# A change to a kernel

A Trainium2 kernel in raw Bass. Each change is traced through the code before it is run; then its result is given, and at the end why.

## The inputs

The reference program's inputs, by name, type and shape:

~~~text
x: float32 [64, 128, 128]
ctx_1024: float32 [64, 77, 128]
fside_BxSxS2_0: float32 [64, 128, 77]
mask_BxSxS2_ff0: float32 [64, 128, 77]
L0_attn_w_qkv: float32 [384, 128]
L0_attn_w_swiglu: float32 [256, 128]
L0_attn_w_out: float32 [128, 128]
L0_xattn_Wq: float32 [128, 128]
L0_xattn_bq: float32 [128]
L0_xattn_Wk: float32 [128, 128]
L0_xattn_bk: float32 [128]
L0_xattn_Wv: float32 [128, 128]
L0_xattn_bv: float32 [128]
L0_xattn_Wo: float32 [128, 128]
L0_xattn_bo: float32 [128]
L0_ffn_router_w: float32 [8, 128]
L0_ffn_expert_bias: float32 [8]
L0_ffn_w1: float32 [8, 256, 128]
L0_ffn_w3: float32 [8, 256, 128]
L0_ffn_w2: float32 [8, 128, 256]
L0_ffn_sw1: float32 [2, 256, 128]
L0_ffn_sw3: float32 [2, 256, 128]
L0_ffn_sw2: float32 [2, 128, 256]
L1_attn_W_in: float32 [128, 512]
L1_attn_b_in: float32 [512]
L1_attn_conv_w: float32 [256, 1, 4]
L1_attn_conv_b: float32 [256]
L1_attn_x_proj_w: float32 [256, 48]
L1_attn_dt_proj_w: float32 [16, 256]
L1_attn_dt_bias: float32 [256]
L1_attn_A_log: float32 [256, 16]
L1_attn_D_param: float32 [256]
L1_attn_W_out: float32 [256, 128]
L1_attn_b_out: float32 [128]
L1_xattn_Wq: float32 [128, 1024]
L1_xattn_bq: float32 [1024]
L1_xattn_Wk: float32 [128, 1024]
L1_xattn_bk: float32 [1024]
L1_xattn_Wv: float32 [128, 1024]
L1_xattn_bv: float32 [1024]
L1_xattn_Wo: float32 [1024, 128]
L1_xattn_bo: float32 [128]
L1_xattn_ln_gamma: float32 [128]
L1_xattn_ln_beta: float32 [128]
L1_ffn_w_gate: float32 [512, 128]
L1_ffn_w_up: float32 [512, 128]
L1_ffn_w_down: float32 [128, 512]
~~~

## The kernel

This version passes the check below. Parts that the changes do not touch are left out, as marked.

~~~python
from contextlib import ExitStack
import numpy as np
import concourse.bass as bass
from concourse import mybir
F32 = mybir.dt.float32
BF16 = mybir.dt.bfloat16
U32 = mybir.dt.uint32
ALU = mybir.AluOpType
ACT = mybir.ActivationFunctionType
AX = mybir.AxisListType
ds = bass.ds
B, T, D = 64, 128, 128
S2 = 77
GB = 4
NG = B // GB
GT = GB * T
ROW = D + 2
REGION = B * T
ET = 256
LONGEST = B * T // ET
TILES = 2 * B * T // ET + 7
FILL_ROWS = 16
# ... lines 23 to 29 left out
        self.sem = sem
        self.per_pass = per_pass
    def at(self, done, k):
        return done * self.per_pass + k
def behind(i, n):
    return not isinstance(i, int) or i >= n
def clear_spent(core, sp):
    for signal in core.spent:
        sp.sem_clear(signal.sem)
class Core:
    to_whole = 1.5 * 2.0 ** 23
    def __init__(self, nc, ctx, ins, out):
        self.nc, self.ctx, self.ins, self.out = nc, ctx, ins, out
        self.spent, self.spent_ctx = [], ExitStack()
        self.own, self.own_ctx = [], ExitStack()
    def sb(self, name, shape, dt=F32):
        return self.ctx.enter_context(self.nc.sbuf_tensor(name, shape, dt))
    def next_signals(self):
        self.spent_ctx.close()
        self.spent, self.spent_ctx = self.own, self.own_ctx
        self.own, self.own_ctx = [], ExitStack()
    def lasting(self, name, per_pass):
        return Signal(self.ctx.enter_context(self.nc.semaphore(name)), per_pass)
    def sig(self, name, per_pass=1):
        self.own.append(Signal(self.own_ctx.enter_context(self.nc.semaphore(name)), per_pass))
        return self.own[-1]
def setup(core):
    nc = core.nc
    with nc.Block() as block:
        @block.sync
        def _(sp):
            for phase in "a":
                for name in WEIGHTS[phase]:
                    sp.dma_start(core.w[name][:], core.ins[name]).then_inc(core.landed[phase].sem, 16)
        @block.scalar
        def _(act):
            for g in range(EARLY):
                act.dma_start(core.x[:, g * GB:(g + 1) * GB, :],
                              core.ins["x"][g * GB:(g + 1) * GB, :, :].rearrange("b t d -> t b d")
                              ).then_inc(core.x_early[g].sem, 16)
        @block.gpsimd
        def _(pool):
            nc.gpsimd.memset(core.fill[:, :, 0:D], 0.0)
            nc.gpsimd.memset(core.fill[:, :, D], NO_ROW)
            nc.gpsimd.memset(core.fill[:, :, D + 1], 0.0)
            nc.gpsimd.memset(core.minus_half[:, :], -0.5)
            nc.gpsimd.memset(core.euler[:, :], float(np.e))
            nc.gpsimd.memset(core.ln_eps[:, :], LN_EPS)
            nc.gpsimd.memset(core.rms_eps[:, 0:GB], 4 * RMS_EPS)
            nc.gpsimd.memset(core.rms_eps[:, GB:2 * GB], RMS_EPS)
# ... lines 80 to 113 left out
def phase_aft(core):
    nc = core.nc
    x = core.x
    with ExitStack() as ctx:
        def sb(name, shape, dt=F32):
            return ctx.enter_context(nc.sbuf_tensor(name, shape, dt))
        def ps(name, shape, dt=F32):
            return ctx.enter_context(nc.psum_tensor(name, shape, dt))
# ... lines 122 to 186 left out
        block = ctx.enter_context(nc.Block())
        @block.sync
        def _(sp):
# ... lines 190 to 195 left out
            for phase in "bmsc":
                for name in WEIGHTS[phase]:
                    sp.dma_start(core.w[name][:], core.ins[name]).then_inc(core.landed[phase].sem, 16)
            for n in range(FILLS):
                own = slice(n * 128 * FILL_ROWS, (n + 1) * 128 * FILL_ROWS)
                sp.dma_start(core.rows_dram[own, :].rearrange("(p r) d -> p (r d)", r=FILL_ROWS),
                             core.fill[:, :, :].rearrange("p r d -> p (r d)")).then_inc(core.filled.sem, 16)
            clear_spent(core, sp)
            sp.wait_ge(core.landed["b"].sem, core.landed["b"].value)
# ... lines 205 to 244 left out
        def _(act):
            def square_x(g):
                if g < EARLY:
                    act.wait_ge(core.x_early[g].sem, core.x_early[g].value)
# ... lines 249 to 381 left out
        def _(pe):
            def turn_x(g):
# ... lines 384 to 388 left out
                for j in range(GB):
                    last = nc.tensor.transpose(turn_ps[:, j * 128:(j + 1) * 128], xn[:, j, :], core.ident[:, :])
# ... lines 391 to 412 left out
            def sum_w(g):
# ... lines 414 to 416 left out
                nc.tensor.matmul(wsum_ps[:, :], core.upper[:, :],
                                 w_kv[:, 0, :, :].rearrange("p a b -> p (a b)"),
                                 start=True, stop=True).then_inc(wsum_ready.sem, 1)
            def sum_kv(g):
# ... lines 421 to 423 left out
                nc.tensor.matmul(kvsum_ps[:, :], core.upper[:, :],
                                 w_kv[:, 1, :, :].rearrange("p a b -> p (a b)"),
                                 start=True, stop=True).then_inc(kvsum_ready.sem, 1)
            def turn_y(g):
                pe.wait_ge(y_steps.sem, y_steps.at(g, 3))
                pe.wait_ge(xnT_ready.sem, xnT_ready.at(min(g + 2, NG - 1), 1))
                for j in range(GB):
                    last = nc.tensor.transpose(turn_ps[:, j * 128:(j + 1) * 128],
                                               y[:, j * 128:(j + 1) * 128], core.ident[:, :])
# ... lines 433 to 469 left out
            pe.wait_ge(core.landed["a"].sem, core.landed["a"].value)
            over_periods(step)
def phase_cross0(core):
# ... lines 473 to 476 left out
    slots, v_slots = 5, 6
    with ExitStack() as ctx:
        def sb(name, shape, dt=F32):
            return ctx.enter_context(nc.sbuf_tensor(name, shape, dt))
        def ps(name, shape, dt=F32):
            return ctx.enter_context(nc.psum_tensor(name, shape, dt))
# ... lines 483 to 536 left out
        block = ctx.enter_context(nc.Block())
        @block.sync
        def _(sp):
            def load(i, s):
# ... lines 541 to 548 left out
                for n, name in enumerate(("fside", "mask")):
# ... lines 550 to 553 left out
            clear_spent(core, sp)
            sp.wait_ge(core.landed["m"].sem, core.landed["m"].value)
            sp.wait_ge(core.filled.sem, core.filled.value)
# ... lines 557 to 699 left out
        def _(pe):
            def turn_x(i, s):
# ... lines 702 to 704 left out
                nc.tensor.transpose(xT_ps, xs[:, s, :], core.ident[:, :]).then_inc(x_turned.sem, 1)
# ... lines 706 to 712 left out
            def score(i, s):
# ... lines 714 to 719 left out
                for r in range(quads):
                    rows = slice(32 * r, 32 * r + 32)
                    last = nc.tensor.matmul(s_ps[:, r, 0:per * S2], qT[rows, s, :],
                                            k_own[rows, s, :, :].rearrange("p j s -> p (j s)"),
                                            start=True, stop=True)
                last.then_inc(scored.sem, 1)
            def turn_p(i, s, j):
# ... lines 727 to 732 left out
                for r in range(quads):
                    last = nc.tensor.transpose(turn_ps[0:S2, j % 2, r * 128:(r + 1) * 128],
                                               p[:, s, per * r + j, :], core.ident[:, :])
# ... lines 736 to 756 left out
            def step(i, s):
                if on(i, 5):
                    turn_x(i + 5, s)
                if on(i, 0):
                    turn_p(i, s, 0)
                    turn_p(i, s, 1)
                if on(i, 5):
                    project(i + 5, s)
                if on(i, -1):
                    project_out(i - 1, (s - 1) % slots)
                if on(i, 0):
                    mix(i, s, 0)
                    turn_p(i, s, 2)
                    mix(i, s, 1)
                    turn_p(i, s, 3)
                if on(i, 4):
                    score(i + 4, (s + 4) % slots)
                if on(i, 0):
# ... lines 775 to 788 stand in the diff
    slots = 5
    with ExitStack() as ctx:
        def sb(name, shape, dt=F32):
            return ctx.enter_context(nc.sbuf_tensor(name, shape, dt))
        def ps(name, shape, dt=F32):
            return ctx.enter_context(nc.psum_tensor(name, shape, dt))
        core.next_signals()
        def sig(name, per_pass=1):
            return core.sig(name, per_pass)
        ones = sb("m_ones", [128, 128])
        which = sb("m_which", [128, top_k, GB * routed])
        shift = sb("m_shift", [128, B])
        xs = sb("m_xs", [128, slots, top_k, GB, ROW])
        xT = sb("m_xT", [128, 2, GT])
        logits = sb("m_logits", [128, GB, routed])
        above = sb("m_above", [128, GB, routed, routed])
        tied = sb("m_tied", [128, GB, routed, routed])
        rank = sb("m_rank", [128, GB, routed])
# ... lines 807 to 810 left out
        mine = sb("m_mine", [128, top_k, GB, routed])
# ... lines 812 to 815 left out
        picked = sb("m_picked", [128, top_k, GB, routed])
        position = sb("m_position", [128, top_k * GB])
        index = sb("m_index", [128, slots, top_k * GB], U32)
# ... lines 819 to 825 left out
        passed = sb("m_passed", [128, TILES, routed])
        passed_tiles = sb("m_passed_tiles", [128, TILES, routed])
        owner = sb("m_owner", [128, TILES])
        start = sb("m_start", [128, TILES])
        g_ps = ps("m_g_ps", [128, 2, GT])
        u_ps = ps("m_u_ps", [128, 2, GT])
        o_ps = ps("m_o_ps", [128, 2, GT])
        turn_ps = ps("m_turn_ps", [128, GT])
        small_ps = ps("m_small_ps", [128, GT])
        r_ps = small_ps[:, 0:GB * routed].rearrange("p (b e) -> p b e", b=GB)
        before_ps = small_ps[:, 64:64 + GB * routed]
        count_ps = small_ps[:, 128:128 + routed]
        constants = sig("m_constants", 3)
        shifted = sig("m_shifted", 2)
        x_normed = sig("m_x_normed")
        x_doubled = sig("m_x_doubled")
        ids_set = sig("m_ids_set")
        x_turned = sig("m_x_turned")
        xT_ready = sig("m_xT_ready")
        routed_ready = sig("m_routed_ready")
        route_steps = sig("m_route_steps", 15)
        powered = sig("m_powered")
# ... lines 848 to 863 stand in the diff
        @block.gpsimd
        def _(pool):
            def set_ids(g):
                if g >= slots:
                    all_scattered(pool, g - slots)
                nc.gpsimd.tensor_copy(xs[:, g % slots, :, :, D], core.w["m_ids"][:, :, g * GB:(g + 1) * GB]
                                      ).then_inc(ids_set.sem, 1)
            def power(g):
                pool.wait_ge(route_steps.sem, route_steps.at(g, 10))
                nc.gpsimd.tensor_tensor(gap[:, :], core.euler[:, 0:GB], gap[:, :], ALU.pow).then_inc(powered.sem, 1)
            def scatter(g):
                pool.wait_ge(x_doubled.sem, x_doubled.at(g, 1))
                pool.wait_ge(ids_set.sem, ids_set.at(g, 1))
                pool.wait_ge(route_steps.sem, route_steps.at(g, 15))
                pool.wait_ge(place_steps.sem, place_steps.at(g, 4))
                for k in range(top_k):
                    for j in range(GB):
                        n = k * GB + j
                        nc.gpsimd.indirect_dma_start(
                            core.rows_dram[:, :], bass.IndirectOffsetOnAxis(index[:, g % slots, n:n + 1], 0),
                            xs[:, g % slots, k, j, :], None).then_inc(scattered[g % slots].sem, 16)
# ... lines 885 to 901 left out
        def _(act):
            def normalise(g):
                if g >= slots:
                    act.wait_ge(left.sem, left.at(g - slots, 1))
# ... lines 906 to 944 left out
        def _(dve):
# ... lines 946 to 966 left out
            def choose(g):
# ... lines 968 to 973 left out
                nc.vector.tensor_scalar(chosen[:, :, :], rank[:, :, :], float(top_k), None, ALU.is_lt)
                nc.vector.tensor_tensor(mine[:, :, :, :].rearrange("p k b e -> p k (b e)"),
                                        rank[:, :, :].rearrange("p b e -> p (b e)").unsqueeze(1).broadcast_to(
                                            [128, top_k, GB * routed]),
# ... lines 978 to 998 left out
            def position_rows(g):
# ... lines 1000 to 1004 left out
                nc.vector.tensor_tensor(picked[:, :, :, :].rearrange("p k b e -> p k (b e)"),
                                        mine[:, :, :, :].rearrange("p k b e -> p k (b e)"),
                                        place_at[:, :, :].rearrange("p b e -> p (b e)").unsqueeze(1).broadcast_to(
                                            [128, top_k, GB * routed]), ALU.mult).then_inc(place_steps.sem, 1)
# ... lines 1009 to 1021 left out
            def leave_group(g):
                dve.wait_ge(downed.sem, downed.at(g, 1))
                nc.vector.tensor_tensor(x[:, g * GB:(g + 1) * GB, :], xs[:, g % slots, 0, :, 0:D],
                                        o_ps[:, g % 2, :].rearrange("p (b d) -> p b d", b=GB),
                                        ALU.add).then_inc(left.sem, 1)
            def make_table():
# ... lines 1028 to 1030 left out
                by_expert = [128, TILES, routed]
# ... lines 1032 to 1041 left out
                                             ALU.add).then_inc(table_steps.sem, 1)
                step(4)
                nc.vector.tensor_tensor(passed[:, :, :], tiles_end[:, :].unsqueeze(1).broadcast_to(by_expert),
                                        t_of.unsqueeze(2).broadcast_to(by_expert),
                                        ALU.is_le).then_inc(table_steps.sem, 1)
                step(5)
                nc.vector.tensor_tensor(passed_tiles[:, :, :], passed[:, :, :],
                                        tiles[:, :].unsqueeze(1).broadcast_to(by_expert), ALU.mult)
                nc.vector.tensor_reduce(owner[:, :], passed[:, :, :], AX.X, ALU.add).then_inc(table_steps.sem, 1)
                step(6)
                nc.vector.tensor_reduce(start[:, :], passed_tiles[:, :, :], AX.X, ALU.add)
                nc.vector.tensor_scalar(table[1][:, :], owner[:, :], float(routed - 1), None,
                                        ALU.min).then_inc(table_steps.sem, 1)
                step(7)
                nc.vector.tensor_tensor(start[:, :], t_of, start[:, :], ALU.subtract)
                nc.vector.tensor_scalar(owner[:, :], owner[:, :], float(REGION // ET), None,
                                        ALU.mult).then_inc(table_steps.sem, 1)
                step(8)
# ... lines 1060 to 1066 stand in the diff
            dve.wait_ge(constants.sem, constants.at(0, 1))
            for g in range(NG):
                compare(g)
                hidden(g, 0)
                choose(g)
                hidden(g, 1)
                if g >= 1:
                    leave_group(g - 1)
                position_rows(g)
                hidden(g, 2)
                weigh(g)
                hidden(g, 3)
            make_table()
            leave_group(NG - 1)
        @block.tensor
        def _(pe):
            def turn_x(g):
                pe.wait_ge(x_normed.sem, x_normed.at(g, 1))
                if g >= 1:
                    pe.wait_ge(xT_ready.sem, xT_ready.at(g - 1, 1))
                for j in range(GB):
                    last = nc.tensor.transpose(turn_ps[:, j * 128:(j + 1) * 128], xs[:, g % slots, 0, j, 0:D],
                                               core.ident[:, :])
                last.then_inc(x_turned.sem, 1)
            def router(g):
                pe.wait_ge(xT_ready.sem, xT_ready.at(g, 1))
                if g >= 1:
                    pe.wait_ge(place_steps.sem, place_steps.at(g - 1, 1))
                for j in range(GB):
                    last = nc.tensor.matmul(r_ps[:, j, :], xT[:, g % 2, j * 128:(j + 1) * 128],
                                            core.w["m_router"][:, :], start=True, stop=True)
                last.then_inc(routed_ready.sem, 1)
            def count_all():
                pe.wait_ge(route_steps.sem, route_steps.at(NG - 1, 12))
                pe.wait_ge(place_steps.sem, place_steps.at(NG - 1, 1))
                nc.tensor.matmul(count_ps, ones[:, :], chosen_sum[:, NG % 2, 0, :], start=True,
                                 stop=True).then_inc(counted.sem, 1)
            def place(g):
                pe.wait_ge(route_steps.sem, route_steps.at(g, 12))
                nc.tensor.matmul(before_ps, core.upper[:, :], chosen[:, :, :].rearrange("p b e -> p (b e)"),
                                 start=True, stop=False)
                nc.tensor.matmul(before_ps, ones[:, :], chosen_sum[:, g % 2, :, :].rearrange("p b e -> p (b e)"),
                                 start=False, stop=True).then_inc(placed.sem, 1)
# ... lines 1110 to 1118 left out
            def down(g):
                pe.wait_ge(h_ready.sem, h_ready.at(g, shared_units))
                if g >= 2:
                    pe.wait_ge(left.sem, left.at(g - 2, 1))
                for j in range(GB):
                    for n in range(shared_units):
                        last = nc.tensor.matmul(o_ps[:, g % 2, j * 128:(j + 1) * 128],
                                                h[:, g % 2, n, j * 128:(j + 1) * 128], core.w["m_w2"][:, n, :],
                                                start=(n == 0), stop=(n == shared_units - 1))
                last.then_inc(downed.sem, 1)
            pe.wait_ge(constants.sem, constants.at(0, 1))
            turn_x(0)
            router(0)
            for g in range(NG):
                up(g, 0)
                up(g, 1)
                if g >= 1:
                    down(g - 1)
                if g + 1 < NG:
                    turn_x(g + 1)
                place(g)
                up(g, 2)
                if g + 1 < NG:
                    router(g + 1)
# ... lines 1143 to 1149 stand in the diff
    with ExitStack() as ctx:
        def sb(name, shape, dt=F32):
            return ctx.enter_context(nc.sbuf_tensor(name, shape, dt))
        def ps(name, shape, dt=F32):
            return ctx.enter_context(nc.psum_tensor(name, shape, dt))
        core.next_signals()
        def sig(name, per_pass=1):
            return core.sig(name, per_pass)
        xg = sb("e_xg", [128, x_slots, lots, ROW])
        w = sb("e_w", [128, w_slots, 3 * halves, 128])
        xT = sb("e_xT", [128, 2, ET])
        silu = sb("e_silu", [128, 2, halves * ET])
        h = sb("e_h", [128, 2, halves, ET])
        y = sb("e_y", [128, y_slots, lots, D])
        index = sb("e_index", [128, y_slots, lots], U32)
        g_ps = ps("e_g_ps", [128, 2, halves * ET])
        u_ps = ps("e_u_ps", [128, 2, halves * ET])
        o_ps = ps("e_o_ps", [128, 2, 512])
        turn_ps = ps("e_turn_ps", [128, 2, 512])
        x_in = [sig(f"e_x_in{n}", 16) for n in range(x_slots)]
        w_in = [sig(f"e_w_in{n}", 16) for n in range(w_slots)]
        x_turned = sig("e_x_turned")
        xT_ready = sig("e_xT_ready")
        g_ready = sig("e_g_ready")
        u_ready = sig("e_u_ready")
        silu_ready = sig("e_silu_ready")
        h_ready = sig("e_h_ready")
        downed = sig("e_downed")
        indexed = sig("e_indexed")
# ... lines 1179 to 1190 stand in the diff
                first = sp.value_load(table[0][0:1, t:t + 1], min_val=0, max_val=8 * REGION)
                if t >= x_slots:
                    sp.wait_ge(x_turned.sem, x_turned.at(t - x_slots, 1))
                    sp.wait_ge(y_ready.sem, y_ready.at(t - x_slots, 1))
                    sp.wait_ge(x_in[t % x_slots].sem, x_in[t % x_slots].at(t // x_slots, 0))
                sp.dma_start(xg[:, t % x_slots, :, :],
                             core.rows_dram[ds(first, ET), :].rearrange("(b p) d -> p b d", b=lots)
                             ).then_inc(x_in[t % x_slots].sem, 16)
            def load_w(t):
                owner = sp.value_load(table[1][0:1, t:t + 1], min_val=0, max_val=7)
                if t >= w_slots:
                    sp.wait_ge(downed.sem, downed.at(t - w_slots, 1))
                    sp.wait_ge(w_in[t % w_slots].sem, w_in[t % w_slots].at(t // w_slots, 0))
# ... lines 1204 to 1218 stand in the diff
                pool.wait_ge(indexed.sem, indexed.at(t, 1))
                pool.wait_ge(y_ready.sem, y_ready.at(t, 1))
                for j in range(lots):
                    nc.gpsimd.indirect_dma_start(
                        y_dram[:, :], bass.IndirectOffsetOnAxis(index[:, t % y_slots, j:j + 1], 0),
                        y[:, t % y_slots, j, :], None, bounds_check=2 * B * T - 1,
                        oob_is_err=False).then_inc(scattered[t % y_slots].sem, 16)
            for t in range(TILES - y_slots, TILES):
                all_scattered(pool, t)
        @block.scalar
        def _(act):
            def copy_xT(t):
                act.wait_ge(x_turned.sem, x_turned.at(t, 1))
                if t >= 2:
                    act.wait_ge(u_ready.sem, u_ready.at(t - 2, 1))
                nc.scalar.activation(xT[:, t % 2, :], turn_ps[:, t % 2, 0:ET], ACT.Copy).then_inc(xT_ready.sem, 1)
            def open_gate(t):
# ... lines 1236 to 1241 left out
            for t in range(TILES):
                open_gate(t)
                if t + 2 < TILES:
                    copy_xT(t + 2)
            act.wait_ge(core.landed["s"].sem, core.landed["s"].value)
            nc.scalar.activation(core.decay_rate[:, :, :], core.w["s_A_log"][:, :, :], ACT.Exp).then_inc(rates.sem, 1)
        @block.vector
        def _(dve):
            def take_index(t):
                landed(dve, x_in, t)
                if t >= y_slots:
                    all_scattered(dve, t - y_slots)
                nc.vector.tensor_copy(index[:, t % y_slots, :], xg[:, t % x_slots, :, D]).then_inc(indexed.sem, 1)
# ... lines 1255 to 1261 left out
            def weigh(t):
                dve.wait_ge(downed.sem, downed.at(t, 1))
                for j in range(lots):
                    last = nc.vector.tensor_scalar(y[:, t % y_slots, j, :], o_ps[:, t % 2, j * D:(j + 1) * D],
                                                   xg[:, t % x_slots, j, D + 1:D + 2], None, ALU.mult)
                last.then_inc(y_ready.sem, 1)
            for t in range(TILES):
# ... lines 1269 to 1272 left out
            weigh(TILES - 1)
            dve.wait_ge(core.landed["s"].sem, core.landed["s"].value)
# ... lines 1275 to 1290 left out
            nc.vector.tensor_tensor(core.skip_w[:, :, :], core.ident[:, :].unsqueeze(1).broadcast_to([128, halves, 128]),
# ... lines 1292 to 1297 left out
        def _(pe):
            def turn_x(t):
                landed(pe, x_in, t)
                if t >= 2:
                    pe.wait_ge(xT_ready.sem, xT_ready.at(t - 2, 1))
                for j in range(lots):
                    last = nc.tensor.transpose(turn_ps[:, t % 2, j * 128:(j + 1) * 128], xg[:, t % x_slots, j, 0:D],
                                               core.ident[:, :])
                last.then_inc(x_turned.sem, 1)
            def up(t):
                pe.wait_ge(xT_ready.sem, xT_ready.at(t, 1))
                landed(pe, w_in, t)
# ... lines 1310 to 1315 left out
                for n in range(halves):
                    value = nc.tensor.matmul(u_ps[:, t % 2, n * ET:(n + 1) * ET], w[:, t % w_slots, halves + n, :],
                                             xT[:, t % 2, :], start=True, stop=True)
                value.then_inc(u_ready.sem, 1)
            def down(t):
                pe.wait_ge(h_ready.sem, h_ready.at(t, 1))
                if t >= 2:
                    pe.wait_ge(y_ready.sem, y_ready.at(t - 2, 1))
                for j in range(lots):
                    for n in range(halves):
                        last = nc.tensor.matmul(o_ps[:, t % 2, j * D:(j + 1) * D],
                                                h[:, t % 2, n, j * 128:(j + 1) * 128],
                                                w[:, t % w_slots, 2 * halves + n, :],
                                                start=(n == 0), stop=(n == halves - 1))
                last.then_inc(downed.sem, 1)
            turn_x(0)
            turn_x(1)
            for t in range(TILES):
                up(t)
                if t + 2 < TILES:
                    turn_x(t + 2)
# ... lines 1337 to 1343 stand in the diff
    deep = 4
    chunks = 4
    per_chunk = states // chunks
    rows_bc, rows_dt = slice(0, 2 * states), slice(2 * states, 2 * states + rank)
    rows_all = 2 * states + rank
    aside = (3, 7, 13)
    inline = [n for n in range(states) if n not in aside]
    drives = 3
    def turn_of(g, n):
        return g * len(inline) + inline.index(n)
    def inline_upto(n):
        return len([k for k in inline if k < n])
    def aside_upto(n):
        return len([k for k in aside if k < n])
    with ExitStack() as ctx:
        def sb(name, shape, dt=F32):
            return ctx.enter_context(nc.sbuf_tensor(name, shape, dt))
        def ps(name, shape, dt=F32):
            return ctx.enter_context(nc.psum_tensor(name, shape, dt))
# ... lines 1363 to 1393 left out
        y_added = [[core.lasting(f"s_y_added{k}{n}", 16) for n in range(len(added))] for k in range(2)]
# ... lines 1395 to 1448 left out
        lots = -(-B * S2 // 128)
# ... lines 1450 to 1453 left out
        core.vp_dram = nc.dram_tensor("c_vp_scratch", [B * S2, 16 * 128], F32, kind="Internal").ap()
        lot_in = [sig(f"s_lot_in{n}", 16) for n in range(lot_slots)]
        core.lot_out = [sig(f"s_lot_out{n}", 16) for n in range(stages)]
# ... lines 1457 to 1463 left out
                return [(n + 0.5, bank, n + 2.5) for n in range(7, states) for bank in range(2)]
            return [(n + 0.5, bank, n + 2.5) for n in range(states) for bank in range(2) if (n <= 13, n >= 4)[bank]]
        lot_at = [(g, n, bank, g + taken // states, taken % states)
                  for g in range(NG) for n, bank, taken in slots_of(g)]
        def made_at(g, n):
            return [unit for unit, lot in enumerate(lot_at) if lot[0:2] == (g, n)]
        def taken_at(g, first, stop):
            return [unit for unit, lot in enumerate(lot_at) if lot[3] == g and first <= lot[4] < stop]
        def bank_of(unit):
            return lot_at[unit][2]
        def lot_width(j):
            return min(128, B * S2 - 128 * j)
        one_part = sb("s_one_part", [128, 8])
        spread_bv = drive[:, 0, :, :].rearrange("p h (b t) -> p (h b) t", t=128)
        wqk, wvo = core.w["c_wqk"], core.w["c_wvo"]
        fold_blocks = 8
        def head_rows(h):
# ... lines 1481 to 1487 stand in the diff
                for k in range(2):
                    first = k * B * T + g * GT
                    sp.dma_start(read[:, g, k, :].rearrange("p (b d) -> p b d", b=GB),
                                 core.y_dram[first:first + GT, :].rearrange("(b p) d -> p b d", b=GB)
                                 ).then_inc(y_in[k][g].sem, 16)
            def store_rows(g):
                sp.wait_ge(proj_copied.sem, proj_copied.at(g, 1))
                sp.dma_start(bc_dram[ds(g, 1), :, :].rearrange("a n t -> (a n) t"), bc_rows[:, :]
                             ).then_inc(bc_stored.sem, 16)
                sp.wait_ge(bc_stored.sem, bc_stored.at(g, 16))
            def load_b(g, c):
                if behind(g, 1):
                    sp.wait_ge(driven.sem, driven.at(g - 1, per_chunk * (c + 1)))
                    sp.wait_ge(b_in[c].sem, b_in[c].at(g, 0))
                own = slice(per_chunk * c, per_chunk * (c + 1))
                sp.dma_start(b_sb[:, own, :].rearrange("p n t -> p (n t)"),
                             bc_dram[ds(g, 1), own, :].rearrange("a n t -> a (n t)").broadcast_to(
                                 [128, per_chunk * GT])).then_inc(b_in[c].sem, 16)
            def load_c(g, c):
                slot = c_in[c % 2]
                if c >= 2:
                    sp.wait_ge(read_out.sem, read_out.at(g, 2 * inline_upto(per_chunk * (c - 1))))
                    sp.wait_ge(aside_read.sem, aside_read.at(g, aside_upto(per_chunk * (c - 1))))
                elif behind(g, 1):
                    sp.wait_ge(read_out.sem, read_out.at(g - 1, 2 * inline_upto(per_chunk * (c + 3))))
                    sp.wait_ge(aside_read.sem, aside_read.at(g - 1, aside_upto(per_chunk * (c + 3))))
                if c >= 2 or behind(g, 1):
                    sp.wait_ge(slot.sem, slot.at(g, 16 * (c // 2)))
                own = slice(states + per_chunk * c, states + per_chunk * (c + 1))
# ... lines 1517 to 1522 stand in the diff
            load_b(0, 0)
            load_c(0, 0)
            load_b(0, 1)
            load_c(0, 1)
            load_b(0, 2)
            load_b(0, 3)
            def load_lot(j):
                slot = lot_in[j % lot_slots]
                if j >= lot_slots:
                    sp.wait_ge(lot_made.sem, lot_made.at(parts * (j - lot_slots) + parts - 1, 1))
                    sp.wait_ge(slot.sem, slot.at(j // lot_slots, 0))
                sp.dma_start(lotT[:, j % lot_slots, 0:lot_width(j)],
                             core.ins["ctxT"].rearrange("p a s -> p (a s)")[:, 128 * j:128 * j + lot_width(j)]
                             ).then_inc(slot.sem, 16)
            def store_lots(g, first, stop):
                for unit in taken_at(g, first, stop):
                    j, n = unit // parts, unit % parts
# ... lines 1540 to 1542 left out
                    if n == parts - 1 and j + lot_slots < lots:
# ... lines 1544 to 1552 left out
                store_lots(g, 5, 8)
                if g + 1 < NG:
                    load_b(g + 1, 1)
                store_lots(g, 8, 10)
                load_c(g, 3)
                store_lots(g, 10, 12)
                if g + 1 < NG:
                    load_b(g + 1, 2)
                store_lots(g, 12, 13)
                if g + 1 < NG:
                    load_c(g + 1, 0)
                store_lots(g, 13, 16)
                if g + 1 < NG:
                    load_b(g + 1, 3)
                store_lots(g + 1, 0, 1)
                if g + 1 < NG:
                    load_c(g + 1, 1)
            store_lots(NG, 1, states)
# ... lines 1571 to 1576 stand in the diff
            pool.wait_ge(fold_begun.sem, fold_begun.at(0, 2))
            nc.gpsimd.tensor_tensor(centre[:, :], centre[:, :], core.ident[:, :], ALU.add).then_inc(fold_laid.sem, 1)
            nc.gpsimd.tensor_tensor(one_part[:, :], one_part[:, :], core.w["c_bq"][:, :],
                                    ALU.mult).then_inc(fold_laid.sem, 1)
            pool.wait_ge(fold_begun.sem, fold_begun.at(0, 3))
            nc.gpsimd.tensor_tensor(spread_bv, spread_bv,
                                    core.w["c_bv"][:, :].unsqueeze(2).broadcast_to([128, fold_blocks, 128]),
                                    ALU.mult).then_inc(fold_laid.sem, 1)
            nc.gpsimd.memset(xT[:, :, 0:taps - 1], 0.0).then_inc(cleared.sem, 1)
            nc.gpsimd.memset(dtT[:, :], 1.0).then_inc(cleared.sem, 1)
            def add_bo(g, s):
                pool.wait_ge(x_normed.sem, x_normed.at(g, 1))
                nc.gpsimd.tensor_tensor(x[:, ds(g * GB, GB), :], xs[:, :, :],
                                        core.w["s_bo"][:, :].unsqueeze(1).broadcast_to([128, GB, 128]),
                                        ALU.add).then_inc(bo_added.sem, 1)
            def fix_conv(g, s):
                pool.wait_ge(z_copied.sem, z_copied.at(g, halves))
                first = conv[:, :, :, 0:taps - 1]
# ... lines 1595 to 1634 left out
            def add_experts(n, k):
# ... lines 1636 to 1638 left out
                nc.gpsimd.dma_start(x[:, first:stop, :],
                                    core.y_dram[k * B * T + first * T:k * B * T + stop * T, :].rearrange(
# ... lines 1641 to 1669 left out
        def _(act):
# ... lines 1671 to 1674 left out
            def normalise(g, s):
                for n, batch in enumerate(batches):
# ... lines 1677 to 1984 left out
        def _(pe):
            def lot_gone(g, n, bank):
                before = [unit for unit, lot in enumerate(lot_at) if lot[0:2] < (g, n) and lot[2] == bank]
# ... lines 1988 to 2012 left out
            def turn(g, s):
# ... lines 2014 to 2017 left out
                for j in range(GB):
                    last = nc.tensor.transpose(f0_ps[:, j * 128:(j + 1) * 128], xs[:, j, :], core.ident[:, :])
# ... lines 2020 to 2067 left out
            def sum_state(g, s, n):
                r = turn_of(g, n)
                for m in range(halves):
                    pe.wait_ge(read_out.sem, read_out.at(0, 2 * r + m + 1))
                    last = nc.tensor.matmul(y_ps[:, m, :], core.ident[:, :], read[:, r % deep, m, :],
                                            start=False, stop=(n == states - 1))
                last.then_inc(summed.sem, 1)
            def sum_aside(g, n):
                k = g * len(aside) + aside.index(n)
                pe.wait_ge(aside_read.sem, aside_read.at(0, k + 1))
                for m in range(halves):
                    last = nc.tensor.matmul(y_ps[:, m, :], core.ident[:, :], state_aside[:, k % 2, m, :],
# ... lines 2080 to 2129 left out
            def fold_offset():
# ... lines 2131 to 2134 left out
                nc.tensor.matmul(f1_ps[:, 0:128], core.ident[:, :], core.w["c_bo"][:, :],
                                 start=False, stop=True).then_inc(offset_ready.sem, 1)
            def fold_bias():
                pe.wait_ge(query_taken.sem, query_taken.at(0, 2))
                for h in range(2 * fold_blocks):
                    b, rows = h // 2, head_rows(h)
                    last = nc.tensor.matmul(decay[:, h % 2, 1, b:b + 1], wqk[rows, b, :],
                                            core.w["c_bk"][rows, b:b + 1], start=True, stop=True)
                last.then_inc(bias_ready.sem, 1)
            def fold_keys(k):
# ... lines 2145 to 2147 left out
                for h in range(8 * k, 8 * k + 8):
                    b, rows = h // 2, head_rows(h)
                    last = nc.tensor.matmul(state[:, h % 2, 128 * (b % 4):128 * (b % 4 + 1)],
                                            wqk[rows, fold_blocks + b, :], wqk[rows, b, :], start=True, stop=True)
                last.then_inc(keys_ready.sem, 1)
            def fold_values(k):
                if k >= 1:
                    pe.wait_ge(values_taken.sem, values_taken.at(0, k))
                for h in range(8 * k, 8 * k + 8):
                    b, rows = h // 2, head_rows(h)
                    last = nc.tensor.matmul(y_ps[:, h % 2, 128 * (b % 4):128 * (b % 4 + 1)],
                                            wvo[rows, b, :], wvo[rows, fold_blocks + b, :], start=True, stop=True)
# ... lines 2160 to 2183 left out
def phase_cross1(core):
# ... lines 2185 to 2188 left out
    rows = heads * S2
    lumps = -(-rows // 128)
    last_lump = rows - 128 * (lumps - 1)
    begin, ahead_x, ahead_turn, ahead_k, ahead_v = 7, 5, 4, 7, 2
    p_slots, xT_slots, vp_slots = 2, 4, 3
    with ExitStack() as ctx:
        def sb(name, shape, dt=F32):
            return ctx.enter_context(nc.sbuf_tensor(name, shape, dt))
        def ps(name, shape, dt=F32):
            return ctx.enter_context(nc.psum_tensor(name, shape, dt))
# ... lines 2199 to 2278 left out
        block = ctx.enter_context(nc.Block())
        @block.sync
        def _(sp):
# ... lines 2282 to 2289 left out
            def load_values(i):
                stored = min(units, (((i + 1) * S2 - 1) // 128 + 1) * heads * 128 // 512)
                for n, out in enumerate(lot_out):
# ... lines 2293 to 2301 left out
                sp.dma_start(vp[0:last_lump, i % vp_slots, lumps - 1, :], own[whole:rows, :]).then_inc(slot.sem, 16)
# ... lines 2303 to 2308 left out
            for name in WEIGHTS["q"]:
                sp.dma_start(core.w[name][:], core.ins[name]).then_inc(core.landed["q"].sem, 16)
            for i in range(-begin, B + 2):
                step(i)
            clear_spent(core, sp)
            sp.wait_ge(core.landed["q"].sem, core.landed["q"].value)
# ... lines 2315 to 2422 left out
        def _(dve):
# ... lines 2424 to 2475 left out
            def sum_weights():
                dve.wait_ge(core.landed["q"].sem, core.landed["q"].value)
                for n, w in enumerate(ternary_of):
# ... lines 2479 to 2481 left out
                nc.vector.tensor_copy(core.ident16[:, :], core.ident[:, :])
            def round_weights():
# ... lines 2484 to 2489 left out
                for n, w in enumerate(ternary_of):
# ... lines 2491 to 2494 left out
                for n, w in enumerate(ternary_of):
# ... lines 2496 to 2498 left out
                for n, w in enumerate(ternary_of):
# ... lines 2500 to 2534 left out
        def _(pe):
# ... lines 2536 to 2538 left out
            def turn_x(i):
                pe.wait_ge(x_normed.sem, x_normed.at(i, 1))
                follow(x_no[i])
                nc.tensor.transpose(f_ps[:, x_no[i] % 2, 0:128], xs[:, i % 2, :],
                                    core.ident[:, :]).then_inc(front_ready.sem, 1)
# ... lines 2544 to 2568 left out
            def turn_p(i, r):
# ... lines 2570 to 2578 left out
                for c in lumps_of(r):
                    last = nc.tensor.transpose(turn_ps[0:width(c), r % 2, (c % 4) * 128:(c % 4 + 1) * 128],
                                               share[:, i % 2, 128 * c:128 * c + width(c)], core.ident[:, :])
# ... lines 2582 to 2609 left out
def phase_quantised(core):
# ... lines 2611 to 2616 left out
    with ExitStack() as ctx:
        def sb(name, shape, dt=F32):
            return ctx.enter_context(nc.sbuf_tensor(name, shape, dt))
        def ps(name, shape, dt=F32):
            return ctx.enter_context(nc.psum_tensor(name, shape, dt))
# ... lines 2622 to 2674 left out
        def on(k, d, count=pairs):
# ... lines 2676 to 2679 left out
        block = ctx.enter_context(nc.Block())
# ... lines 2681 to 2781 left out
        def _(dve):
# ... lines 2783 to 2836 left out
            def leave(k, g, s):
# ... lines 2838 to 2845 left out
                for e in range(2):
                    dve.wait_ge(added.sem, added.at(k, e + 1))
                    dve.sem_inc(stat_begun.sem, 1)
# ... lines 2849 to 2920 left out
def build(nc, ins, out):
    with ExitStack() as ctx:
        core = Core(nc, ctx, ins, out)
        core.x = core.sb("x", [128, B, 128])
        core.stats = core.sb("stats", [128, B, 6])
        core.mean = core.sb("mean", [128, B])
        core.rstd = core.sb("rstd", [128, B])
        core.stat_gap = core.sb("stat_gap", [128, B])
        core.stat_root = core.sb("stat_root", [128, B])
        core.stat_turn = core.sb("stat_turn", [128, B])
        core.minus_half = core.sb("minus_half", [128, B])
        core.euler = core.sb("euler", [128, 32])
        core.ln_eps = core.sb("ln_eps", [128, 1])
        core.neg_rate = core.sb("neg_rate", [128, 2, 16])
        core.rms_eps = core.sb("rms_eps", [128, 2 * GB])
        core.key_bias = core.sb("key_bias", [128, 16])
        core.decay_rate = core.sb("s_decay_rate", [128, 2, 16])
        core.tap_sum = core.sb("s_tap_sum", [128, 2])
        core.conv_bias = core.sb("s_conv_bias", [128, 2])
        core.early = core.sb("s_early", [128, 2, 3])
        core.skip_w = core.sb("s_skip_w", [128, 2, 128])
        core.folded = ctx.enter_context(nc.semaphore("folded"))
        core.rooted = ctx.enter_context(nc.semaphore("rooted"))
        core.rows_dram = nc.dram_tensor("m_rows_scratch", [FILLS * 128 * FILL_ROWS, ROW], F32, kind="Internal").ap()
        core.filled = Landed(ctx.enter_context(nc.semaphore("filled")), FILLS)
        core.x_early = [Landed(ctx.enter_context(nc.semaphore(f"x_early{g}")), 1) for g in range(EARLY)]
        core.w = {}
        core.landed = {phase: Landed(ctx.enter_context(nc.semaphore(f"weights_{phase}")), len(names))
                       for phase, names in WEIGHTS.items()}
        def place(phases, within):
            for phase in phases:
                for name in WEIGHTS[phase]:
# ... lines 2953 to 2967 stand in the diff
        core.w_mean = core.sb("q_w_mean", [128, 3])
        core.whole = core.sb("q_whole", [128, 1])
        phase_cross1(core)
        phase_quantised(core)
        core.spent_ctx.close()
        core.own_ctx.close()
class Landed:
    def __init__(self, sem, count):
        self.sem = sem
        self.value = 16 * count
WEIGHTS = {
    "a": ["ident", "a_wqkvT", "upper", "a_wuvT", "a_woutT"],
    "b": ["b_wq", "b_wk", "b_wv", "b_wo", "b_bq", "b_bk", "b_bv", "b_bo", "head_mask"],
    "m": ["m_router", "m_bias", "m_earlier", "m_w1", "m_w3", "m_w2", "m_ids", "m_region",
          "m_tile_of", "m_tile_end"],
    "s": ["s_bo", "s_b_in", "s_A_log", "s_conv_w", "s_taps", "s_conv_b", "s_D", "s_w_in",
          "s_x_proj", "s_dt_proj", "s_w_out"],
# ... lines 2985 to 2987 left out
def layout(inputs):
# ... lines 2989 to 3003 left out
    return {
        "x": c(i["x"]),
        "ident": np.eye(128, dtype=np.float32),
        "upper": np.triu(np.ones((128, 128), np.float32)),
# ... lines 3008 to 3054 left out
        "m_tile_of": c(np.tile(np.arange(TILES, dtype=np.float32), (128, 1))),
# ... lines 3056 to 3068 left out
~~~

## The check

Each version is built for the chip and then run in the instruction-level simulator with its race detector on. The run must end, and the outputs must be finite and agree with the reference within bounds. A version can fail by a data race, a semaphore race, a deadlock, NaN or inf, wrong values, a read of memory that it has not written, or a refusal by the build. The simulator fills memory that was never written with NaN and refuses most reads of bytes that still belong to an earlier tile. The race detector takes semaphore waits and drains, with what follows from them, as order. Queue order serves between TensorE's matmuls and transposes, except in the row-tile case below; on another engine it does not order a compute instruction's write after an earlier compute instruction's read, whatever the distance. It also counts as data races, when nothing orders them, two engines on one PSUM bank and 32-partition quadrant, reads included; two matmuls from different row tiles of one tiling mode into one bank and quadrant; and two Pool instructions in which different Q7 cores both read or both write the same 16 partitions, the cores being counted from each operand's start partition. A wait on an engine's compute instruction covers its earlier compute instructions. Most reads of SBUF or PSUM bytes last written under another tensor's name are refused, padding included.

## Change 1, to the kernel above

~~~diff
--- before.py
+++ after.py
@@ -775,14 +775,17 @@
                     mix(i, s, 2)
                     mix(i, s, 3)
             around(pe, step)
-def phase_moe(core):
+def phase_moe(core, block):
     nc = core.nc
     with ExitStack() as ctx:
         table = [ctx.enter_context(nc.sbuf_tensor(f"m_table{n}", [128, TILES], U32)) for n in range(2)]
         core.y_dram = nc.dram_tensor("m_y_scratch", [2 * B * T, D], F32, kind="Internal").ap()
-        route_and_share(core, table)
-        run_experts(core, table, core.y_dram)
-def route_and_share(core, table):
+        core.tabled = core.lasting("tabled", 1)
+        core.rows_scattered = [core.lasting(f"m_scattered{n}", 128) for n in range(5)]
+        core.y_scattered = [core.lasting(f"e_scattered{n}", 32) for n in range(8)]
+        route_and_share(core, table, block)
+        run_experts(core, table, core.y_dram, block)
+def route_and_share(core, table, block):
     nc = core.nc
     x = core.x
     shared_units, routed, top_k = 4, 8, 2
@@ -848,16 +851,16 @@
         counted = sig("m_counted")
         placed = sig("m_placed")
         place_steps = sig("m_place_steps", 4)
-        scattered = [core.lasting(f"m_scattered{n}", 16 * top_k * GB) for n in range(slots)]
+        scattered = core.rows_scattered
         up_ready = sig("m_up_ready", shared_units)
         silu_ready = sig("m_silu_ready", shared_units)
         h_ready = sig("m_h_ready", shared_units)
         downed = sig("m_downed")
         left = sig("m_left")
+        core.shared_left = left
         table_steps = sig("m_table_steps", 9)
         def all_scattered(eng, g):
             eng.wait_ge(scattered[g % slots].sem, scattered[g % slots].at(g // slots, 16 * top_k * GB))
-        block = ctx.enter_context(nc.Block())
         @block.sync
         def _(sp):
             clear_spent(core, sp)
@@ -1060,7 +1063,7 @@
                 nc.vector.tensor_tensor(start[:, :], start[:, :], owner[:, :], ALU.add).then_inc(table_steps.sem, 1)
                 step(9)
                 nc.vector.tensor_scalar(table[0][:, :], start[:, :], float(routed * REGION // ET), float(ET),
-                                        ALU.min, ALU.mult)
+                                        ALU.min, ALU.mult).then_inc(core.tabled.sem, 1)
             nc.vector.tensor_scalar(shift[:, :], core.mean[:, :], -1.0, None, ALU.mult).then_inc(shifted.sem, 1)
             dve.wait_ge(shifted.sem, shifted.at(0, 1))
             nc.vector.tensor_tensor(shift[:, :], shift[:, :], core.rstd[:, :], ALU.mult).then_inc(shifted.sem, 1)
@@ -1143,7 +1146,7 @@
                 up(g, 3)
             count_all()
             down(NG - 1)
-def run_experts(core, table, y_dram):
+def run_experts(core, table, y_dram, block):
     nc = core.nc
     halves, lots = 2, ET // 128
     x_slots, w_slots, y_slots, ahead = 8, 5, 8, 4
@@ -1179,12 +1182,11 @@
         rates = sig("e_rates")
         prepared = sig("e_prepared", 3)
         y_ready = sig("e_y_ready")
-        scattered = [core.lasting(f"e_scattered{n}", 16 * lots) for n in range(y_slots)]
+        scattered = core.y_scattered
         def landed(eng, slots, t):
             eng.wait_ge(slots[t % len(slots)].sem, slots[t % len(slots)].at(t // len(slots), 16))
         def all_scattered(eng, t):
             eng.wait_ge(scattered[t % y_slots].sem, scattered[t % y_slots].at(t // y_slots, 16 * lots))
-        block = ctx.enter_context(nc.Block())
         @block.sync
         def _(sp):
             def load_x(t):
@@ -1204,15 +1206,18 @@
                 sp.dma_start(w[:, t % w_slots, :, :],
                              core.ins["m_we"][ds(owner, 1), :, :, :].rearrange("a p n d -> (a p) n d")
                              ).then_inc(w_in[t % w_slots].sem, 16)
-            clear_spent(core, sp)
-            sp.wait_ge(core.landed["s"].sem, core.landed["s"].value)
-            sp.wait_ge(core.landed["c"].sem, core.landed["c"].value)
+            sp.wait_ge(core.tabled.sem, 1)
+            sp.wait_ge(core.shared_left.sem, core.shared_left.at(NG - 1, 1))
+            for n, rows in enumerate(core.rows_scattered):
+                sp.wait_ge(rows.sem, rows.at(len(range(n, NG, len(core.rows_scattered))), 0))
             for t in range(ahead):
                 load_x(t)
             for t in range(TILES):
                 load_w(t)
                 if t + ahead < TILES:
                     load_x(t + ahead)
+                if t == 1:
+                    clear_spent(core, sp)
         @block.gpsimd
         def _(pool):
             for t in range(TILES):
@@ -1337,7 +1342,7 @@
                 if t >= 1:
                     down(t - 1)
             down(TILES - 1)
-def phase_scan(core):
+def phase_scan(core, block):
     nc = core.nc
     x = core.x
     halves, states, rank, taps = 2, 16, 16, 4
@@ -1481,7 +1486,6 @@
             return slice(64 * (h % 2), 64 * (h % 2 + 1))
         def quad_of(w, k, m):
             return w[:, fold_blocks * m + 4 * k:fold_blocks * m + 4 * k + 4, :].rearrange("p h d -> p (h d)")
-        block = ctx.enter_context(nc.Block())
         @block.sync
         def _(sp):
             def load_y(g):
@@ -1517,6 +1521,8 @@
                 sp.dma_start(c_sb[:, c % 2, :, :].rearrange("p n t -> p (n t)"),
                              bc_dram[ds(g, 1), own, :].rearrange("a n t -> a (n t)").broadcast_to(
                                  [128, per_chunk * GT])).then_inc(slot.sem, 16)
+            for n, rows in enumerate(core.y_scattered):
+                sp.wait_ge(rows.sem, rows.at(len(range(n, TILES, len(core.y_scattered))), 0))
             for g in range(added[0].start):
                 load_y(g)
             store_rows(0)
@@ -1571,6 +1577,8 @@
             clear_spent(core, sp)
         @block.gpsimd
         def _(pool):
+            pool.wait_ge(core.landed["s"].sem, core.landed["s"].value)
+            pool.wait_ge(core.landed["c"].sem, core.landed["c"].value)
             nc.gpsimd.memset(centre[:, :], -1.0 / D).then_inc(fold_begun.sem, 1)
             nc.gpsimd.memset(one_part[:, :], 1.0 / D).then_inc(fold_begun.sem, 1)
             nc.gpsimd.memset(spread_bv, 1.0).then_inc(fold_begun.sem, 1)
@@ -2953,15 +2961,17 @@
                     keep = ctx if name == "ident" else within
                     core.w[name] = keep.enter_context(nc.sbuf_tensor(f"w_{name}", list(ins[name].shape), F32))
         place("sc", ctx)
-        with ExitStack() as layer0:
-            place("abm", layer0)
-            core.fill = layer0.enter_context(nc.sbuf_tensor("fill", [128, FILL_ROWS, ROW], F32))
-            core.ident, core.upper = core.w["ident"], core.w["upper"]
-            setup(core)
-            phase_aft(core)
-            phase_cross0(core)
-            phase_moe(core)
-        phase_scan(core)
+        layer0 = ExitStack()
+        place("abm", layer0)
+        core.fill = layer0.enter_context(nc.sbuf_tensor("fill", [128, FILL_ROWS, ROW], F32))
+        core.ident, core.upper = core.w["ident"], core.w["upper"]
+        setup(core)
+        phase_aft(core)
+        phase_cross0(core)
+        with nc.Block() as block:
+            phase_moe(core, block)
+            layer0.close()
+            phase_scan(core, block)
         place("q", ctx)
         core.ident16 = core.sb("q_ident16", [128, 128], BF16)
         core.ternary = core.sb("q_ternary", [128, 3, 512], BF16)
~~~

### Trace

1. Hunks in order.
 - `phase_moe(core, block)`: one block is passed in; `tabled`, five `m_scattered` and eight `e_scattered` semaphores are now created before both halves.
 - `route_and_share`: uses `core.rows_scattered`, publishes `left` as `core.shared_left`, loses its own Block.
 - `make_table`: the last write of `table[0]` now increments `tabled`.
 - `run_experts`: loses its Block. The SP waits on "s" and "c" go. Waits on `tabled`, `shared_left` and `rows_scattered` come. `clear_spent` moves to t == 1.
 - `phase_scan`: loses its Block. SP waits on `y_scattered`; Pool waits on landed "s" and "c".
 - `build`: `layer0` is closed by hand inside the shared Block, before `phase_scan`.

2. Constants. NG = 64/4 = 16, TILES = 2·64·128/256 + 7 = 71. The old per-pass values were 16·2·4 = 128 and 16·2 = 32, and the literals 128 and 32 match. Slot counts 5 and 8 match `slots = 5` and `y_slots = 8`.

3. Row-scatter waits. `len(range(n, 16, 5))` gives 4, 3, 3, 3, 3, so the values are 512 and 384. Group 15 uses slot 0 on its fourth pass: 3·128 + 128 = 512. Each wait is met only by every DMA of its slot, and the full count means landed data. For y, `len(range(n, 71, 8))` gives 9 for n = 0 to 6 and 8 for n = 7, so 288 and 256. Tile 64 ends at 8·32 + 32 = 288, tile 63 at 7·32 + 32 = 256. No count is unreachable.

4. Does SP read the table too early? `table[1]` is written at table step 7 or before, `table[0]` last with `.then_inc(core.tabled.sem, 1)`. `sp.wait_ge(core.tabled.sem, 1)` precedes each `value_load`, and a wait on an engine's compute instruction covers its earlier compute instructions. Closed.

5. Can an experts load overwrite routing buffers in use? `xg` and `w` may lie over `xs`, `h`, `chosen` and others.
 - DVE: its last routing instruction is `leave_group(15)`, which makes `left` 16; SP waits `shared_left.at(15, 1)` = 16.
 - PE: `down(15)` is last and is covered by `downed` before `leave_group(15)`.
 - Pool: `scatter(15)` reads `xs` and `index`; these are the DMAs of step 3.
 - ACT: its gate output feeds `h_ready`, which feeds `down`. Its lines are left out, but the printed data chain reaches `left`.
 The first loads are therefore behind all printed routing accesses.

6. Do the other engines enter experts early? PE `turn_x(0)` begins with `landed(pe, x_in, t)`. ACT `copy_xT` waits `x_turned`. DVE `take_index` waits `x_in`. Pool waits `indexed` and `y_ready`. Everything hangs from SP's first load. In PSUM, routing uses 2+2+2+1+1 = 8 banks and experts 2+2+2+2 = 8. The first transpose into `turn_ps` comes after `x_in[0]`, which is after `leave_group(15)`, so no DVE read of the small bank or `o_ps` overlaps.

7. Is the clear at t == 1 ordered with the routing waits? SP already waited for `left` at 16, `tabled` and every row scatter. PE's last waits precede `downed`; DVE's precede `left`; Pool's waits on `x_doubled`, `ids_set`, `route_steps` and `place_steps` precede the last scatter DMAs. SP is the last waiter on `left` itself, in its own order. Closed for printed waits.

8. Can a reused semaphore be waited on while stale? `next_signals` in `run_experts` frees cross0's semaphores, which SP clears as its first act in the merged block. The first PE wait on `x_in[0]` has no earlier edge from that clear, whereas a block end stood between before. The increments that meet it come from DMAs SP issues after the clear, so once met by them the wait is behind the clear. Stale value 16 could pass it only if SP had not run its first instructions during all 16 groups. Whether the checker objects before the join is not shown; this stays a possible C, low.

9. The scan's `next_signals` frees routing's semaphores, cleared at t == 1. After that SP issues `load_w(2)`, `load_x(6)` and on to tile 70. PE, ACT and DVE reach the scan only through tile 70, and Pool through `y_ready` of tile 70, all behind the clear. The experts' own signals are cleared by the scan's final `clear_spent`, well after their last waits. Closed.

10. Scan's first Pool writes: `centre`, `one_part`, `spread_bv`. Pool ends experts with `all_scattered` for t = 63 to 70, one per slot, so every y scatter has read `y`. `y_ready.at(70, 1)` covers the DVE weigh, hence PE `down(70)` and the last `xg`, `w`, `h` and `silu` uses. The table reads by SP precede the issue of `w` for tile 70, which PE awaited. The "m" weights were last read in routing. Closed.

11. Reads of `y_dram` in the scan. `load_y` on SP follows the eight `y_scattered` waits. `add_experts` issues `nc.gpsimd.dma_start` from Pool, which has waited out the last use of every slot. The Trainium skill says same-queue DMAs are not ordered without the semaphore; both readers hold that wait.

12. Weights "s" and "c" lost their SP wait. ACT and DVE each keep `wait_ge(core.landed["s"]...)` in experts. Pool waits for both before `fold_begun`, so folding that starts from Pool's increments inherits "c". PE's first fold lines are left out; `fold_bias` waits `query_taken`, consistent with such a chain.

13. What of ACT and DVE entering the scan while the last scatters still read `y`? DVE finishes `weigh(70)` and the `prepared` steps while `y` may still be read by DMA. ACT may finish its experts part even before `weigh(70)`. Normalising needs x with experts added for the first groups, which SP loads only after the y scatters; fold work waits on Pool. The opening ACT and DVE lines are left out, so an ungated scratch write cannot be excluded, nor shown. PE `turn` into `f0_ps` reads `xs`, so it follows normalisation.

14. Constants such as `skip_w` and `neg_rate` lost the block end between write and read. Later waits on DVE cover its earlier writes, and `rates` ties ACT's `Exp` to DVE if waited there; those lines are also left out. They remain a moderate risk.

15. Space: the scan's tensors are placed after `layer0.close()`, as before, and moe tensors are gone by then. The peak is unchanged. Calling `@block.sync` thrice on one Block appears only here; the printed code needs each body traced at its own call, and nothing printed shows that refused.

16. Weighing. No printed line yields a certain fault. Riskiest is the scan's first writes over `y` and `xg`: for Pool they close by `all_scattered(pool, t)` over the last eight tiles, for SP by the `y_scattered` loop. Remaining doubt is a data race at the hidden opening ACT or DVE lines, then the stale-semaphore question. The forecast is a pass with that reservation.

Verdict before the run: it passes the check (chance of passing: 64 in 100).

### Result

The version passed the check.

## Why change 1 passed

A near version failed with a data race:

~~~text
RaceCondition: Single-core race (core 0)
WRITE(e_xg) without proper synchronization with prior op READ(m_xs) which is DVE instruction #1175, but this WRITE is only synchronized with DVE instructions through #1174. The current op is SDMA packets on HWDGE queue of SP (qSPDynamicHW) engines 0,1,2,3,4,5,6,7,8,9,10,11,12,13,14,15 (#281 on engine 0).
Prior Instruction I-11958 : DVE TensorTensor wait:S[m_downed]>=16 out=[dt.float32@x_set+7680:[[8192, 128], [1, 512]]] in=[dt.float32@m_xs_set:[[5200, 128], [130, 4], [1, 128]], dt.float32@m_o_ps_set+512:[[1024, 128], [1, 512]]] op=AluOpType.add  update:S[m_left]++1
[cut]
~~~

From that version to this one:

~~~diff
--- before.py
+++ after.py
@@ -782,5 +782,4 @@
         core.y_dram = nc.dram_tensor("m_y_scratch", [2 * B * T, D], F32, kind="Internal").ap()
         core.tabled = core.lasting("tabled", 1)
-        core.shared_left = core.lasting("shared_left", 1)
         core.rows_scattered = [core.lasting(f"m_scattered{n}", 128) for n in range(5)]
         core.y_scattered = [core.lasting(f"e_scattered{n}", 32) for n in range(8)]
@@ -859,4 +858,5 @@
         downed = sig("m_downed")
         left = sig("m_left")
+        core.shared_left = left
         table_steps = sig("m_table_steps", 9)
         def all_scattered(eng, g):
@@ -1082,5 +1082,4 @@
             make_table()
             leave_group(NG - 1)
-            dve.sem_inc(core.shared_left.sem, 1)
         @block.tensor
         def _(pe):
@@ -1209,5 +1208,5 @@
                              ).then_inc(w_in[t % w_slots].sem, 16)
             sp.wait_ge(core.tabled.sem, 1)
-            sp.wait_ge(core.shared_left.sem, 1)
+            sp.wait_ge(core.shared_left.sem, core.shared_left.at(NG - 1, 1))
             for n, rows in enumerate(core.rows_scattered):
                 sp.wait_ge(rows.sem, rows.at(len(range(n, NG, len(core.rows_scattered))), 0))
~~~

With the block end gone, SP's first `load_x` writes `e_xg` by DMA over memory that held `m_xs`, so it must follow every routing read of it. Beside the scatter DMAs, the last DVE read is `leave_group(NG - 1)`: `nc.vector.tensor_tensor(...)` reads `xs[:, g % slots, 0, :, 0:D]` and carries `.then_inc(left.sem, 1)`. SP waits on that same signal, `core.shared_left.at(NG - 1, 1)` = 15 + 1 = 16, before any load.

The near version waited for `shared_left` >= 1, raised by a separate `dve.sem_inc(core.shared_left.sem, 1)` after `leave_group(NG - 1)`. Its message names DVE #1175, with `wait:S[m_downed]>=16` and `update:S[m_left]++1`, which is group 15's add, and says the DMA write is ordered only through #1174. A free-standing increment did not cover the engine instruction just before it.

The rule is in the skill's PSUM page: sequencer-only semaphore operations wait for earlier instructions to be dispatched, not completed, while an increment attached to the engine instruction fires on completion. The message agrees. The scatter waits do not cover this read, since Pool does not wait for this add before it issues the scatters. Before the change, the block end stood between that read and the load.

On a chip. No chip run of this version is shown, and a pass in the simulator leaves that open.

The trace in hindsight. The forecast was right. Step 5 decided it: it names `leave_group(15)` as the last DVE access and SP's wait for 16. It does not say that the increment sits on the add itself, where a bare `sem_inc` after it would not cover it, and step 16 ranks the scan's first writes as riskier than this handover.

The pass settles for the checker the doubt in step 8 about a stale `x_in[0]`, the hidden ACT and DVE openings in step 13, the constants in step 14, and the repeated `@block.sync` in step 15. Steps 12, 13 and 14 rested on left-out lines; step 5 inferred ACT's part from the data chain.

To carry over. When a block end is replaced by a semaphore wait, check that the awaited increment is attached to the last engine instruction that touches the reused memory, to a later compute instruction of that engine or to a drain after it, or reaches it through another engine's waits; a separate `sem_inc` after it does not show that this instruction has completed, unless its engine has waited for it or drained.
